# A change to a kernel

A Trainium2 kernel in raw Bass. Each change is traced through the code before it is run; then its result is given, and at the end why.

## The inputs

From the reference program:

~~~python
kernel_name = 'mk_xattn_ffn_d2_seqx_r4_6a32d1'
~~~

The reference program's inputs, by name, type and shape:

~~~text
x: float32 [2, 1024, 256]
ctx_1024: float32 [2, 154, 256]
fside_BxSxS2_0: float32 [2, 1024, 154]
mask_BxSxS2_ik0: int32 [2, 1024, 154]
L0_xattn_wq: float32 [256, 256]
L0_xattn_bq: float32 [256]
L0_xattn_wk: float32 [256, 256]
L0_xattn_bk: float32 [256]
L0_xattn_wv: float32 [256, 256]
L0_xattn_bv: float32 [256]
L0_xattn_wo: float32 [256, 256]
L0_xattn_bo: float32 [256]
L0_ffn_gate_w: float32 [8, 256]
L0_ffn_wg: float32 [8, 1024, 256]
L0_ffn_wu: float32 [8, 1024, 256]
L0_ffn_wd: float32 [8, 256, 1024]
L1_xattn_Wq: float32 [256, 256]
L1_xattn_bq: float32 [256]
L1_xattn_Wk: float32 [256, 256]
L1_xattn_bk: float32 [256]
L1_xattn_Wv: float32 [256, 256]
L1_xattn_bv: float32 [256]
L1_xattn_beta_risk: float32 []
L1_xattn_beta_prio: float32 []
L1_xattn_beta_impl: float32 []
L1_ffn_Wg: float32 [8, 256]
L1_ffn_W1: float32 [8, 256, 1024]
L1_ffn_W2: float32 [8, 512, 256]
~~~

## The kernel

This version passes the check below. Parts that the changes do not touch are left out, as marked.

~~~python
from contextlib import ExitStack
import concourse.bass as bass
from concourse import mybir
ALU = mybir.AluOpType
ACT = mybir.ActivationFunctionType
AX = mybir.AxisListType.X
F32, F16, BF16 = mybir.dt.float32, mybir.dt.float16, mybir.dt.bfloat16
I32, U32 = mybir.dt.int32, mybir.dt.uint32
P = 128
D = 256
KC = D // P
H = 16
DK = D // H
B = 2
E = 8
TOP = 2
N = 2048
NT = N // P
GT = 4
NG = NT // GT
GW = GT * P
SK = 154
KM = P
KR = SK - KM
QW = 32
VW = 2 * DK + 1
PENALTY = -1e30
BLK = 256
REGION = N + BLK
MAXBLK = N * TOP // BLK + E
AHEAD = MAXBLK + 2
TB_ROW, TB_PAD = 16, 48
TB_FULL = 64
CH = 1024
STAGES = 3
FAR = 1 << 20
SE = SK + E
DE = D + E
EPS = 1e-5
RW = 2 * D + 8
TOKEN, SECOND, GAIN, FIRST = range(D, D + 4)
class Chain:
    def __init__(self, eng, sem):
        self.eng, self.sem, self.n = eng, sem, 0
    def __call__(self, ins):
        self.n += 1
        ins.then_inc(self.sem, 1)
    def settle(self):
        self.eng.wait_ge(self.sem, self.n)
def two_layers(nc, a, out):
    with ExitStack() as ctx:
        def sb(name, shape, dt=F32):
            return ctx.enter_context(nc.sbuf_tensor(name, shape, dt))
        sems = {}
        def S(name):
            if name not in sems:
                sems[name] = ctx.enter_context(nc.semaphore(name))
            return sems[name]
        ps = ctx.enter_context(nc.psum_tensor("ps", [P, 8, 512], F32))
        psh = ps[:, :, :].bitcast(F16)
        psb = ps[:, :, :].bitcast(BF16)
        rows = nc.dram_tensor("rows", (E * REGION, RW // 2), F32, kind="Internal").ap()
        q_out = nc.dram_tensor("q_out", (NG, 2, D, GW), F16, kind="Internal").ap()
        k_out = nc.dram_tensor("k_out", (B, 2, D, SK), F16, kind="Internal").ap()
        attended = nc.dram_tensor("attended", (N, D), F32, kind="Internal").ap()
        WS = 6144
# ... lines 67 to 73 left out
        def part(arena, at, shape, dt=F32, rows=P):
            size = 1
            for n in shape[1:]:
                size *= n
            width = size * (1 if dt in (F16, BF16) else 2)
            v = arena[0:rows, at:at + width]
            if dt != F16:
                v = v.bitcast(dt)
            if len(shape) > 2:
                names = "abcdef"[:len(shape) - 1]
                v = v.rearrange("p (" + " ".join(names) + ") -> p " + " ".join(names), **dict(zip(names[1:], shape[2:])))
            return v, at + width
# ... lines 86 to 232 left out
        L = [Layer(), Layer()]
# ... lines 234 to 252 left out
        def weighed(t, a, b):
            return ps[:, (6, 7, 0, 1)[t], a:b]
        def q_bank(g):
            return 6 if g == 1 else 2
        def out_bank(g):
            return 2 if g == NG - 1 else 6
        L[0].chunks = [(a[w], 1024 * i, 2048 * n + 1024 * i) for n, w in enumerate(("wg", "wu", "wd")) for i in range(2)]
        L[1].chunks = [(a["W1"], 0, 0), (a["W1"], 1024, 1024), (a["W2"], 0, 2048)]
        def wait_counted(eng, sem, value):
            eng.wait_ge(sem, value)
            eng.sem_inc(S("counted"), 1)
# ... lines 264 to 273 left out
            def load_masks(g):
                b, q0 = g // 2, (g % 2) * GW
                sp.dma_start(mask_raw[:, :, :], a["mask"][g * GW:(g + 1) * GW, :].rearrange("(t p) s -> p t s", p=P)).then_inc(S("ld_mask"), 16)
                sp.dma_start(maskT_raw[:, :], a["maskT"][b, 0:KM, q0:q0 + GW]).then_inc(S("ld_mask"), 16)
                sp.dma_start(maskR_raw[0:KR, :], a["maskT"][b, KM:SK, q0:q0 + GW]).then_inc(S("ld_mask"), 16)
# ... lines 279 to 332 left out
            def keep_rows(l, g, signal):
                sp.dma_start(l.sums[g * GW:(g + 1) * GW, :].rearrange("(t p) d -> p t d", p=P), x[:, g * GT:(g + 1) * GT, :]).then_inc(S(signal), 16)
            def added(l):
                total = sp.value_load(table[l.n][0:1, 8:9], min_val=1, max_val=MAXBLK)
                wait_counted(sp, S(l.r + "_added"), total + 1)
            def fetch(l, e, n):
                src, col, _ = l.chunks[n]
                k = len(l.chunks)
                if isinstance(e, int):
                    if e * k + n >= STAGES:
                        sp.wait_ge(S(f"w_ready{l.n}"), e * k + n - STAGES + 1)
                    w = src[e]
                else:
                    sp.wait_ge(S(f"w_ready{l.n}"), e * k + n - STAGES + 1)
                    w = src[bass.ds(e, 1), :, :].rearrange("e p n -> (e p) n")
                sp.dma_start(stage[:, n % STAGES, :], w[:, col:col + CH]).then_inc(S(f"staged_{n}"), 16)
            def clear_padding(l):
                def clear(e, signal):
                    row = sp.value_load(table[l.n][0:1, bass.ds(e + TB_PAD, 1)], min_val=0, max_val=E * REGION - BLK)
                    sp.dma_start(rows[bass.ds(row, BLK), :].rearrange("(p s) d -> p (s d)", p=P),
                                 zeros[:, :]).then_inc(S(signal), 16)
                sp.wait_ge(S(l.r + "_table"), 1)
                clear(0, l.r + "_padded_first")
                with sp.Fori(1, E) as e:
                    clear(e, l.r + "_padded")
# ... lines 358 to 465 left out
            def low_parts(l, e, slot, chunks):
                k = len(l.chunks)
                for n in chunks:
                    at = l.chunks[n][2]
                    pool.wait_ge(S(f"w_hi{l.n}"), e * k + n + 1)
                    w = l.w(slot)
                    pool.tensor_tensor(w[:, 1, at:at + CH], stage[:, n % STAGES, :], w[:, 0, at:at + CH],
                                       ALU.subtract).then_inc(S(f"w_ready{l.n}"), 1)
# ... lines 474 to 504 left out
            def rest_of_experts(l):
                pool.wait_ge(S(l.r + "_kept"), 16 * NG)
                pool.wait_ge(S(l.r + "_table"), 1)
                with pool.Fori(0, E - 1) as e:
                    add_results(l, e)
                add_results(l, E - 1)
            def power(c, t0, n):
                ch(pool.tensor_scalar(var_p[:, 0:n], mv[c][:, t0:t0 + n, 1], EPS, None, ALU.add))
                ch.settle()
                return pool.tensor_tensor(ry[c][:, t0:t0 + n], var_p[:, 0:n], minus_half[:, 0:n], ALU.pow)
            def scale_and_shift(c, g):
                tg = slice(g * GT, (g + 1) * GT)
                pool.wait_ge(S(c + "_mv"), g + 1)
                ch(power(c, g * GT, GT))
                ch.settle()
                ch(pool.tensor_tensor(shift_p[:, :], mv[c][:, tg, 0], ry[c][:, tg], ALU.mult))
                ch.settle()
                pool.tensor_scalar(nb[c][:, tg], shift_p[:, :], -1.0, None, ALU.mult).then_inc(S(c + "_nb"), 1)
                pool.wait_ge(S(c + "_nb"), g + 1)
            def scatter(l, g):
                r = l.r
                pool.wait_ge(S(r + "_xp"), g + 1)
                pool.wait_ge(S(r + "_slot"), g + 1)
                for t in range(GT):
                    if l.n == 1 and t == 2 and g + 1 < NG:
                        scale_and_shift("r1", g + 1)
                    for k in range(TOP):
                        pool.indirect_dma_start(
                            out=rows, out_offset=bass.IndirectOffsetOnAxis(ap=slot_s[:, g * GT + t, k:k + 1], axis=0),
                            in_=beside_row[g % l.held][:, t, :], in_offset=None, bounds_check=E * REGION - 1,
                            oob_is_err=False).then_inc(S(f"{r}_scattered{g % 2}"), 16)
            def number_rows(l, g):
                ch(pool.iota(beside_row[g % l.held][:, :, TOKEN].bitcast(I32), pattern=[[P, GT]], base=g * GW, channel_multiplier=1))
# ... lines 538 to 575 left out
        def _(pe):
            def mm(o, l, r, start, stop, **kw):
                return pe.matmul(o, l, r, start=start, stop=stop, **kw)
            def project_keys(wn, ctxT, bank):
                for b in range(B):
                    for oc in range(KC):
                        for kc in range(KC):
                            last = mm(ps[:, bank + b, oc * SK:(oc + 1) * SK], w_sb[wn][:, kc, oc * P:(oc + 1) * P], ctxT[:, b, kc, :], kc == 0, kc == 1)
                last.then_inc(S("kv_ps"), 1)
            def project_values(wn, ctxT, bank):
                for b in range(B):
                    for kc in range(KC):
                        mm(ps[:, bank, b * D:(b + 1) * D], ctxT[:, b, kc, 0:KM], w_sb[wn][:, kc, :], kc == 0, kc == 1)
                    for kc in range(KC):
                        rest, rows_of = (ctxR[:, b, kc, :, :].rearrange("p a j -> p (a j)"), P) if wn == "wv" else (ctxT[:, b, kc, KM:SK], KR)
                        last = mm(ps[0:rows_of, bank + 1, b * D:(b + 1) * D], rest, w_sb[wn][:, kc, :], kc == 0, kc == 1)
                last.then_inc(S("kv_ps"), 1)
            def turn(c, g, src, bank=0, done=None):
                pe.wait_ge(S(c + "_ln"), done or g + 1)
                for kc in range(KC):
                    for t in range(GT):
                        last = pe.transpose(ps[:, bank + kc, t * P:(t + 1) * P], src[:, t, kc * P:(kc + 1) * P], ident[:, :])
                last.then_inc(S(c + "_xT_ps"), 1)
            def project_q(c, g, w, bank=2):
                pe.wait_ge(S(c + "_xT"), g + 1)
                for oc in range(KC):
                    for kc in range(KC):
                        last = mm(ps[:, bank + oc, :], w[:, kc, oc * P:(oc + 1) * P], xT[:, kc, :], kc == 0, kc == 1)
                last.then_inc(S(c + "_q_ps"), 1)
# ... lines 605 to 626 left out
            def turn_max(g):
                pe.wait_ge(S("a0_nm"), g + 1)
                if 1 <= g < NG - 1:
                    pe.wait_ge(S("a0_qlo"), KC * (g + 2))
                for t in range(GT):
                    last = pe.transpose(psb[QW:QW + 2 * H, 2, t * P:(t + 1) * P], nm[:, t, :], identb[:, :])
                last.then_inc(S("a0_mT_ps"), 1)
# ... lines 634 to 666 left out
                    for h in range(8):
                        mm(o[:, h, :], p_hi[:, 8 * j + h, tk], v_ext[:, b, 8 * j + h, :], h == 0, False, skip_group_check=True)
                        mm(o[:, h, 0:DK + 1], p_lo[:, 8 * j + h, tk], v_ext[:, b, 8 * j + h, 0:DK + 1], False, False, skip_group_check=True)
                    for r in range(2):
                        q = 2 * j + r
                        mm(o[:, 4 * r:4 * r + 4, :], p_hi[:, H + q, tk], v_rem[:, b, q, :, :], False, False, skip_group_check=True)
                        last = mm(o[:, 4 * r:4 * r + 4, 0:DK + 1], p_lo[:, H + q, tk], v_rem[:, b, q, :, 0:DK + 1], False, r == 1, skip_group_check=True)
                last.then_inc(S("a0_o_ps"), 1)
            def turn_out(g, j):
                pe.wait_ge(S("a0_on"), 4 * g + 2 * j + 2)
                if j == 0 and g < NG - 1:
                    pe.wait_ge(S("a0_oev"), 4 * (g + 1))
                for t in range(2):
                    for kc in range(KC):
                        last = pe.transpose(ps[:, out_bank(g), t * D + kc * P:t * D + (kc + 1) * P], o_n[:, 2 * j + t, kc * P:(kc + 1) * P], ident[:, :])
                last.then_inc(S("a0_oT_ps"), 1)
            def project_out(g, j):
                pe.wait_ge(S("a0_oT"), 2 * g + j + 1)
                if j:
                    pe.wait_ge(S("a0_x"), 2 * g + j)
                elif g == 0:
                    pe.wait_ge(S("ld_w"), 4 * 16)
                    pe.wait_ge(S("bo_set"), 1)
                for t in range(2):
                    o = ps[:, out_bank(g) + 1, t * D:(t + 1) * D]
                    for kc in range(KC):
                        mm(o, oT[:, t, kc * P:(kc + 1) * P], w_sb["wo"][:, kc, :], kc == 0, False)
                    last = mm(o, onesb[:, :], bo3[:, :], False, True)
                last.then_inc(S("a0_op_ps"), 1)
            def turn_rows(g, tiles, bank):
                pe.wait_ge(S("a0_x"), 2 * g + tiles.stop // 2)
                for kc in range(KC):
                    for t in tiles:
                        last = pe.transpose(ps[:, bank + kc, t * P:(t + 1) * P], x[:, g * GT + t, kc * P:(kc + 1) * P], ident[:, :])
                last.then_inc(S("r0_xT_ps"), 1)
            def route_rows(g, tiles, turned):
                pe.wait_ge(S("r0_xT"), turned)
                for t in tiles:
                    for kc in range(KC):
                        last = mm(L[0].lg(g)[:, t * E:(t + 1) * E], xT[:, kc, t * P:(t + 1) * P], gate[:, 0, kc, :], kc == 0, kc == 1)
                if tiles.stop == GT:
                    last.then_inc(S("r0_lg_ps"), 1)
            def route_positions(l, g):
                pe.wait_ge(S(l.r + "_sel"), g + 1)
                if l.n and g:
                    pe.wait_ge(S("r1_slot"), g)
                    pe.wait_ge(S("r1_lg"), g + 1)
                o, sels = l.pos(g), selb[:, :, :].rearrange("p t e -> p (t e)")
                mm(o, earlier[:, :], sels, True, False)
                for n in range(1, GT):
                    mm(o[:, n * E:GT * E], onesb[:, :], sels[:, 0:(GT - n) * E], False, False)
                mm(o.rearrange("p (t e) -> p t e", e=E), onesb[:, :], cumb[:, g, :].unsqueeze(1).broadcast_to([P, GT, E]),
                   False, True).then_inc(S(l.r + "_pos_ps"), 1)
            def route_counts(l):
                pe.wait_ge(S(l.r + "_slot"), NG)
                mm(l.pos(NG - 1)[:, 0:E], onesb[:, :], cumb[:, NG, :], True, True).then_inc(S(l.r + "_cnt_ps"), 1)
            pe.wait_ge(S("ld_k"), 5 * 16)
            project_keys("wk", ctxT, 4)
            pe.wait_ge(S("ld_v"), 2 * 16)
            pe.wait_ge(S("ctx_rep"), 1)
            project_values("wv", ctxT, 6)
            pe.wait_ge(S("ld_wq"), 16)
            turn("a0", 0, xln, done=2)
            project_q("a0", 0, w_sb["wq"])
            for n in range(12):
                score_max(0, n)
                if n == 2:
                    pe.wait_ge(S("k_split"), B)
                    turn("a0", 1, xln, 4, done=3)
                if n == 5:
                    pe.wait_ge(S("kv_done"), 1)
                    project_q("a0", 1, w_sb["wq"], q_bank(1))
            turn_max(0)
            for g in range(NG):
                more = g + 1 < NG
                for u in range(20):
                    score(g, u)
                    if more and 1 <= u < 13:
                        score_max(g + 1, u - 1)
                    if g and u == 2:
                        turn_out(g - 1, 0)
                    if g and u == 5:
                        project_out(g - 1, 0)
                        turn_out(g - 1, 1)
                    if g and u == 9:
                        project_out(g - 1, 1)
                    if g + 2 < NG and u == 13:
                        pe.wait_ge(S("a0_mx"), 12 * (g + 1) + 11)
                        turn("a0", g + 2, xln, done=g + 4)
                    if g and u == 14:
                        turn_rows(g - 1, range(GT), 6)
                    if g + 2 < NG and u == 16:
                        pe.wait_ge(S("a0_mx"), 12 * (g + 2))
                        project_q("a0", g + 2, w_sb["wq"])
                    if g == 0 and u == 17:
                        pe.wait_ge(S("ld_w"), 4 * 16)
                        for n in range(2):
                            for kc in range(KC):
                                last = mm(ps[:, 6, n * E:(n + 1) * E], mean[:, :], gate[:, n, kc, :], kc == 0, kc == 1)
                        last.then_inc(S("kv_ps"), 1)
                if g:
                    route_rows(g - 1, range(GT), g)
                weigh_values(g, 0)
                weigh_values(g, 1)
                if more:
                    turn_max(g + 1)
                else:
                    turn_out(g, 0)
                weigh_values(g, 2)
                if g:
                    route_positions(L[0], g - 1)
                if not more:
                    project_out(g, 0)
                weigh_values(g, 3)
            turn_out(NG - 1, 1)
            pe.wait_ge(S("a0_oev"), 4 * NG - 1)
            turn_rows(NG - 1, range(0, 2), 4)
            project_out(NG - 1, 1)
            route_rows(NG - 1, range(0, 2), NG)
            turn_rows(NG - 1, range(2, GT), 4)
            route_rows(NG - 1, range(2, GT), NG + 1)
            route_positions(L[0], NG - 1)
            route_counts(L[0])
            def experts(l):
                r, tb, pairs = l.r, table[l.n], l.pairs
                def turn_block(g):
                    pe.wait_ge(S(r + "_xraw"), g * 16 + 16)
                    for hf in range(2):
                        for part in range(4):
                            last = pe.transpose(psh[:, 6, part * BLK + hf * P:part * BLK + (hf + 1) * P],
                                                x_raw[:, hf, part * P:(part + 1) * P], identh[:, :])
                    last.then_inc(S(r + "_xbT_ps"), 1)
                def one_block(g, wh, wl, width):
                    pe.wait_ge(S(r + "_xbT"), g + 1)
                    for j in range(pairs):
                        pe.wait_ge(S(r + "_h32"), g * pairs + j + 1)
                        for which, col in enumerate((l.gate_col, l.up_col)):
                            for i in range(2):
                                o = ps[:, 2 * (j % 2) + which, i * BLK:i * BLK + width]
# ... lines 806 to 865 left out
            def project_weighed_values():
                pe.wait_ge(S("ld_v1"), 2 * 16)
                pe.wait_ge(S("folded"), 4)
                for b in range(B):
                    for rem in range(2):
                        for kc in range(KC):
                            rows_of, n = (ctx1[:, b, kc, KM:SK], KR) if rem else (ctx1[:, b, kc, 0:KM], P)
                            mm(ps[0:n, 2 + rem, b * D:(b + 1) * D], rows_of, w_sb["Wv"][:, kc, :], kc == 0, kc == 1)
                        for kc in range(KC):
                            rows_of, n = (ctx1[:, b, kc, KM:SK], KR) if rem else (ctx1[:, b, kc, 0:KM], P)
                            last = mm(ps[0:n, 1, (2 * rem + b) * E:(2 * rem + b + 1) * E], rows_of, gate_v[:, kc, :], kc == 0, kc == 1)
                last.then_inc(S("kv_ps"), 1)
            def turn_tokens(g):
                if g:
# ... lines 880 to 890 left out
            def score_tokens(g):
                pe.wait_ge(S("t1_out"), g + 1)
                if g:
                    pe.wait_ge(S("a1_att"), g)
                for t in range(GT):
                    for kc in range(KC):
                        last = mm(ps[:, 2 + t // 2, (t % 2) * SE:(t % 2 + 1) * SE], xTs[g % 2][:, kc, t * P:(t + 1) * P], folded[:, g // 2, kc, :], kc == 0, kc == 1)
                last.then_inc(S("a1_s_ps"), 1)
            def turn_weights(g):
                pe.wait_ge(S("a1_p"), GT * (g + 1))
                if g:
                    pe.wait_ge(S("a1_plo"), g)
                for t in range(GT):
                    pe.transpose(ps[:, 4, t * P:(t + 1) * P], att[:, g % 2, t, 0:KM], ident[:, :])
                for t in range(GT):
                    last = pe.transpose(ps[0:KR, 5, t * P:(t + 1) * P], att[:, g % 2, t, KM:SK], ident[:, :])
                last.then_inc(S("a1_pT_ps"), 1)
# ... lines 908 to 949 left out
        def _(act):
            def x_evac(c, g, dst, bank=0):
                act.wait_ge(S(c + "_xT_ps"), g + 1)
                act.copy(dst[:, :, :], ps[:, bank:bank + 2, :]).then_inc(S(c + "_xT"), 1)
            def q_parts(g):
                act.wait_ge(S("a0_q_ps"), g + 1)
                if g:
                    act.wait_ge(S("q_sent"), 32 * g)
                for oc in range(KC):
                    act.activation(q_hi[:, oc, :], ps[:, q_bank(g) + oc, :], ACT.Identity, bias=bcol["bq"][:, oc:oc + 1]).then_inc(S("a0_qhi"), 1)
            def gates(l, g):
                act.wait_ge(S(l.r + "_d"), g + 1)
                act.activation(ev[:, :], dv[:, :], ACT.Exp).then_inc(S(l.r + "_e"), 1)
            def high_part(l, e, slot, n):
                at = l.chunks[n][2]
                act.wait_ge(S(f"staged_{n}"), (e + 1 + l.n * E) * 16)
                act.copy(l.w(slot)[:, 0, at:at + CH], stage[:, n % STAGES, :]).then_inc(S(f"w_hi{l.n}"), 1)
            def normalise(c, g, done, tiles=range(GT)):
                act.wait_ge(S(c + "_nb"), done)
                for t in tiles:
                    n = g * GT + t
                    ins = act.activation(xln[:, t, :], x[:, n, :], ACT.Identity, bias=nb[c][:, n:n + 1], scale=ry[c][:, n:n + 1])
                    if c != "a0" or t == GT - 1:
                        ins.then_inc(S(c + "_ln"), 1)
            def normalise_rows(g):
                act.wait_ge(S("a0_xT_ps"), min(g + 3, NG))
                act.wait_ge(S("r0_xp"), g)
                normalise("r0", g, g + 1)
            def rows_turned(g, tiles, bank, turned):
                cols = slice(tiles.start * P, tiles.stop * P)
                act.wait_ge(S("r0_xT_ps"), turned)
                act.copy(xT[:, :, cols], ps[:, bank:bank + 2, cols]).then_inc(S("r0_xT"), 1)
            def out_turned(g, j):
                act.wait_ge(S("a0_oT_ps"), 2 * g + j + 1)
                if j:
                    act.wait_ge(S("a0_op_ps"), 2 * g + j)
                act.copy(oT[:, :, :], ps[:, out_bank(g), :]).then_inc(S("a0_oT"), 1)
            def low_outputs(g, t):
                n, at = 4 * g + t, 4 + 2 * (t % 2)
                act.wait_ge(S("a0_o_ps"), n + 1)
                if n:
                    act.wait_ge(S("a0_oev"), n)
                else:
                    act.wait_ge(S("k_sent"), 16 * KC * B)
                    act.wait_ge(S("bo_set"), 1)
                act.copy(o_lo[:, :, :, :], ps[:, at:at + 2, 0:8 * VW].rearrange("p b (h v) -> p b h v", v=VW)[:, :, :, DK + 1:VW]).then_inc(S("a0_olo"), 1)
            def maxima_turned(g):
                act.wait_ge(S("a0_mT_ps"), g + 1)
                act.copy(edge[QW:QW + 2 * H, g, :], psb[QW:QW + 2 * H, 2, 0:GW]).then_inc(S("a0_mT"), 1)
# ... lines 999 to 1061 left out
            for kc in range(KC):
                act.activation(w_sb["Wq"][:, kc, :], w_sb["Wq"][:, kc, :], ACT.Identity, bias=wq_mean[:, kc:kc + 1]).then_inc(S("keys_out"), 1)
            act.wait_ge(S("kv_ps"), 4)
            act.wait_ge(S("ld_kv1"), 7 * 16)
            for b in range(B):
# ... lines 1067 to 1075 left out
                def load(g):
                    row = act.value_load(tb[0:1, bass.ds(g + TB_ROW, 1)], min_val=0, max_val=E * REGION - BLK)
                    act.dma_start(x_raw[:, :, :].bitcast(F32), rows[bass.ds(row, BLK), :].rearrange("(h p) d -> p h d", p=P)).then_inc(S(r + "_xraw"), 16)
                def one_block(g, coming=None):
                    def split(step):
                        if coming:
                            for n in l.beside[step]:
                                high_part(l, *coming, n)
# ... lines 1084 to 1103 left out
                def blocks_of(e, coming=None):
                    first = act.value_load(tb[0:1, bass.ds(e, 1)], min_val=0, max_val=MAXBLK - 1)
                    end = act.value_load(tb[0:1, bass.ds(e + 1, 1)], min_val=1, max_val=MAXBLK)
                    if coming:
                        one_block(first, coming)
                        with act.If(end - first - 1):
                            with act.Fori(first + 1, end) as g:
                                one_block(g)
                    else:
                        with act.Fori(first, end) as g:
                            one_block(g)
# ... lines 1115 to 1132 left out
            def tokens_turned(g):
                act.wait_ge(S("t1_ps"), g + 1)
                if g >= 2:
                    act.wait_ge(S("a1_s_ps"), g - 1)
                act.copy(xTs[g % 2][:, :, :], ps[:, 0:2, :]).then_inc(S("t1_out"), 1)
            def exponentials(g):
                act.wait_ge(S("a1_nm"), g + 1)
                for t in range(GT):
                    act.activation(att[:, g % 2, t, 0:SK], att[:, g % 2, t, 0:SK], ACT.Exp, bias=mx1[:, g % 2, t:t + 1],
                                   accum_out=den1[:, g % 2, t:t + 1]).then_inc(S("a1_p"), 1)
            def weights_turned(g):
                act.wait_ge(S("a1_pT_ps"), g + 1)
                if g:
                    act.wait_ge(S("a1_o_ps"), g)
                act.copy(pT[:, 0, :], ps[:, 4, :]).then_inc(S("a1_pT"), 1)
                act.copy(pTr[0:KR, 0, :], ps[0:KR, 5, :]).then_inc(S("a1_pT"), 1)
            def tokens_normalised(g):
                if g:
                    act.wait_ge(S("r1_xp"), g)
                normalise("r1", g, g + 1)
                act.wait_ge(S("r1_ln"), GT * (g + 1))
                act.copy(xps[g][:, :, 0:D], xln[:, :, :]).then_inc(S("r1_xhi"), 1)
            def coming_high_parts(e):
                for n in range(len(L[1].chunks)):
                    high_part(L[1], e, e, n)
# ... lines 1158 to 1180 left out
        def _(dve):
            ch = Chain(dve, S("dve_step"))
            def moments(c, t0, n):
                for t in range(n):
                    ch(dve.bn_stats(stats[:, t, :], x[:, t0 + t, :]))
                ch.settle()
                for t in range(n):
                    ch(dve.bn_aggr(mv[c][:, t0 + t, :], stats[:, t, :]))
                ch.settle()
            def moments_for_gpsimd(c, t0, n, done):
                for t in range(n):
                    ch(dve.bn_stats(stats[:, t, :], x[:, t0 + t, :]))
                ch.settle()
                for t in range(n):
                    ins = dve.bn_aggr(mv[c][:, t0 + t, :], stats[:, t, :])
                    if t < n - 1:
                        ch(ins)
                ins.then_inc(S(c + "_mv"), 1)
                dve.wait_ge(S(c + "_mv"), done)
            def low_part_of(l, e, slot, n):
                at, w = l.chunks[n][2], l.w(slot)
                dve.wait_ge(S(f"w_hi{l.n}"), e * len(l.chunks) + n + 1)
                dve.tensor_tensor(w[:, 1, at:at + CH], stage[:, n % STAGES, :], w[:, 0, at:at + CH], ALU.subtract).then_inc(S(f"w_ready{l.n}"), 1)
            def coming_low_parts(e):
                for n in range(len(L[1].chunks)):
                    low_part_of(L[1], e, e, n)
# ... lines 1207 to 1222 left out
            def scale_and_shift(c, t0, n):
                ch(inverse_root(c, t0, n))
                ch.settle()
                dve.scalar_tensor_tensor(nb[c][:, t0:t0 + n], mv[c][:, t0:t0 + n, 0], -1.0, ry[c][:, t0:t0 + n],
                                         ALU.mult, ALU.mult).then_inc(S(c + "_nb"), 1)
            dve.wait_ge(S("consts"), 1)
            ch(dve.tensor_tensor(le[:, :, :], iota8[:, :].unsqueeze(1).broadcast_to([P, 8, 8]),
                                 iota8[:, :].unsqueeze(2).broadcast_to([P, 8, 8]), ALU.is_le))
            ch(dve.tensor_reduce(head_of[:, :], ident[:, :].rearrange("p (h d) -> p h d", d=DK), AX, ALU.max))
            ch(dve.tensor_reduce(quad_of[:, :], ident[:, :].rearrange("p (a j) -> p a j", j=QW)[:, :, 0:KR], AX, ALU.max))
            ch(dve.tensor_tensor(m16[:, :], ident[:, QW:QW + H], ident[:, QW + H:QW + 2 * H], ALU.add))
            ch.settle()
            ch(dve.tensor_copy(msel[:, :, :], m16[:, :].unsqueeze(2).broadcast_to([P, H, P])))
            ch(dve.tensor_tensor(mselr[:, :, :], m16[:, :].unsqueeze(2).broadcast_to([P, H, QW]),
                                 ident[:, 0:QW].unsqueeze(1).broadcast_to([P, H, QW]), ALU.add))
            dve.memset(v_ext[:, :, :, DK:DK + 1], 1.0).then_inc(S("v_blanks"), 1)
            dve.wait_ge(S("v_blanks"), 2)
            dve.wait_ge(S("ld_k"), 5 * 16)
            for b in range(B):
                for kc in range(KC):
                    ins = dve.tensor_copy(ctxR[:, b, kc, :, 0:KR], ctxT[:, b, kc, KM:SK].unsqueeze(1).broadcast_to([P, 4, KR]))
                    if (b, kc) != (B - 1, KC - 1):
                        ch(ins)
            ins.then_inc(S("ctx_rep"), 1)
            dve.wait_ge(S("ld_x0"), 16)
            moments("a0", 0, GT)
            scale_and_shift("a0", 0, GT)
            dve.wait_ge(S("a0_nb"), 1)
            for t in range(2):
                ins = dve.tensor_scalar(xln[:, t, :], x[:, t, :], mv["a0"][:, t, 0:1], ry["a0"][:, t:t + 1], ALU.subtract, ALU.mult)
                if t == 0:
                    ch(ins)
            ins.then_inc(S("a0_ln"), 1)
            def key_parts(b):
                for oc in range(KC):
                    kp, bk, kt = ps[:, 4 + b, oc * SK:(oc + 1) * SK], bcol["bk"][:, oc:oc + 1], k_parts[b]
                    ch(dve.tensor_scalar(kt[:, oc, 0, :], kp, bk, None, ALU.add))
                    ch.settle()
                    ins = dve.scalar_tensor_tensor(kt[:, oc, 1, :], kp, bk, kt[:, oc, 0, :], ALU.add, ALU.subtract)
                    if oc == 0:
                        ch(ins)
                ins.then_inc(S("k_split"), 1)
            def key_blocks(b, oc):
                hs = slice(8 * oc, 8 * oc + 8)
                ins = dve.tensor_tensor(k_blk[:, b, hs, :], k_parts[b][:, oc, 0, :].unsqueeze(1).broadcast_to([P, 8, SK]),
                                        head_of[:, :].unsqueeze(2).broadcast_to([P, 8, SK]), ALU.mult)
                if oc == KC - 1:
                    ins.then_inc(S("keys_set"), 1)
                else:
                    ch(ins)
            def value_parts(b, rem):
                vh = v_tmp[:, :].rearrange("p (h d) -> p h d", d=DK)
                to = v_rem[:, b].rearrange("p q a v -> p (q a) v") if rem else v_ext[:, b]
                ch(dve.tensor_tensor(v_tmp[:, :], ps[:, 6 + rem, b * D:(b + 1) * D], brow["bv"][:, :], ALU.add))
                ch.settle()
                if rem:
                    quads = quad_of[:, :].unsqueeze(1)
                    v4 = v_tmp[:, :].rearrange("p (q a d) -> p q a d", a=4, d=DK)
                    ch(dve.tensor_tensor(v4, v4, quads.unsqueeze(3).broadcast_to([P, 4, 4, DK]), ALU.mult))
                    ch(dve.tensor_copy(v_rem[:, b, :, :, DK], quads.broadcast_to([P, 4, 4])))
                    ch.settle()
                ch(dve.tensor_copy(to[:, :, 0:DK], vh))
                ch.settle()
                ins = dve.tensor_tensor(to[:, :, DK + 1:VW], vh, to[:, :, 0:DK], ALU.subtract)
                if b and rem:
                    ins.then_inc(S("kv_done"), 1)
                else:
                    ch(ins)
                    ch.settle()
            dve.wait_ge(S("kv_ps"), 1)
            key_parts(0)
            dve.wait_ge(S("k_split"), 1)
            for oc in range(KC):
                key_blocks(0, oc)
            key_parts(1)
            dve.wait_ge(S("kv_ps"), 2)
            for n in range(4):
                value_parts(n // 2, n % 2)
            dve.wait_ge(S("ld_x1"), 16)
            moments("a0", GT, GT)
            scale_and_shift("a0", GT, GT)
            def repeat_columns():
                dve.wait_ge(S("ld_kv1"), 7 * 16)
                ch(dve.tensor_copy(bq_rep[:, :, :], bcol["Bq"][:, :].unsqueeze(2).broadcast_to([P, KC, P])))
                dve.tensor_copy(bv_rep[:, :, :], bcol["BvT"][:, :].unsqueeze(2).broadcast_to([P, KC, P])).then_inc(S("folded"), 1)
            def folded_keys():
                dve.wait_ge(S("kv_done"), 2)
                ch(dve.tensor_copy(folded[:, :, :, SK:SE], gate[:, 1, :, :].unsqueeze(1).broadcast_to([P, B, KC, E])))
                dve.wait_ge(S("fold_ps"), 1)
                for b in range(B):
                    ins = dve.tensor_scalar(folded[:, b, :, 0:SK], ps[:, 4 + b, 0:KC * SK].rearrange("p (k s) -> p k s", s=SK), float(D) ** -0.5, None, ALU.mult)
                    if b == 0:
                        ch(ins)
                ins.then_inc(S("folded"), 1)
                dve.wait_ge(S("fold_ps"), 2)
                dve.tensor_scalar(shift[:, :, :].rearrange("p b s -> p (b s)"), ps[:, 0, 0:B * SK], float(D) ** -0.5, None,
                                  ALU.mult).then_inc(S("folded"), 1)
                ch(dve.tensor_copy(gate_b[:, :], ps[:, 0, B * SK + KC * E:B * SK + (KC + 1) * E]))
                ch.settle()
                dve.tensor_copy(gate_v[:, :, :].rearrange("p k e -> p (k e)"), ps[:, 0, B * SK:B * SK + KC * E]).then_inc(S("folded"), 1)
            def weighed_value_parts():
                dve.wait_ge(S("ld_v1"), 2 * 16)
                dve.wait_ge(S("kv_ps"), 5)
                for rem, to, n in ((0, v_hl, P), (1, v_rest, KR)):
                    ch(dve.tensor_tensor(v_sum[0:n, :, 0:D], ps[0:n, 2 + rem, :].rearrange("p (b d) -> p b d", b=B),
                                         brow["Bv"][0:n, :].unsqueeze(1).broadcast_to([n, B, D]), ALU.add))
                    ch(dve.tensor_tensor(v_sum[0:n, :, D:DE], ps[0:n, 1, 2 * rem * E:2 * (rem + 1) * E].rearrange("p (b e) -> p b e", b=B),
                                         gate_b[0:n, :].unsqueeze(1).broadcast_to([n, B, E]), ALU.add))
                    ch.settle()
                    ch(dve.tensor_copy(to[0:n, :, 0, :], v_sum[0:n, :, :]))
                    ch.settle()
                    ins = dve.tensor_tensor(to[0:n, :, 1, :], v_sum[0:n, :, :], to[0:n, :, 0, :], ALU.subtract)
                    if rem == 0:
                        ch(ins)
                        ch.settle()
                ins.then_inc(S("kv_done"), 1)
            def q_low(g):
                for oc in range(KC):
                    dve.wait_ge(S("a0_qhi"), 2 * g + oc + 1)
                    if g and oc == 0:
                        dve.wait_ge(S("q_sent"), 32 * g)
                    dve.scalar_tensor_tensor(q_lo[:, oc, :], ps[:, q_bank(g) + oc, :], bcol["bq"][:, oc:oc + 1], q_hi[:, oc, :],
                                             ALU.add, ALU.subtract).then_inc(S("a0_qlo"), 1)
            def head_outputs(g, t):
                n, at = 4 * g + t, 4 + 2 * (t % 2)
                o = ps[:, at:at + 2, 0:8 * VW].rearrange("p b (h v) -> p b h v", v=VW)
                dve.wait_ge(S("a0_olo"), n + 1)
                if n:
                    dve.wait_ge(S("a0_on"), n)
                ch(dve.tensor_tensor(o_sum[:, :, :, :], o[:, :, :, 0:DK], o_lo[:, :, :, :], ALU.add))
                dve.reciprocal(rden[:, :, :], o[:, :, :, DK]).then_inc(S("a0_oev"), 1)
                dve.wait_ge(S("a0_oev"), n + 1)
                on = o_n[:, t, :].rearrange("p (h d) -> p h d", d=DK)
                dve.tensor_tensor(on, o_sum[:, :, :, :].rearrange("p b h d -> p (b h) d"),
                                  rden[:, :, :].rearrange("p b h -> p (b h)").unsqueeze(2).broadcast_to([P, H, DK]), ALU.mult).then_inc(S("a0_on"), 1)
            def maximum(g, n):
                t, h0, at = n // 3, (n % 3) * 6, 2 * (n % 2)
                dve.wait_ge(S("a0_s_ps"), 12 * g + n + 1)
                if n % 3 < 2:
                    v = ps[:, at:at + 2, 0:3 * SK].rearrange("p b (h s) -> p b h s", s=SK)
                    dve.tensor_reduce(mx[:, t, h0:h0 + 6].rearrange("p (b h) -> p b h", b=2), v, AX, ALU.max).then_inc(S("a0_mx"), 1)
                else:
                    ch(dve.tensor_reduce(mx[:, t, h0:h0 + 3], ps[:, at, 0:3 * SK].rearrange("p (h s) -> p h s", s=SK), AX, ALU.max))
                    dve.tensor_reduce(mx[:, t, h0 + 3:h0 + 4], ps[:, at + 1, 0:SK].unsqueeze(1), AX, ALU.max).then_inc(S("a0_mx"), 1)
            def negate(g):
                dve.wait_ge(S("a0_mx"), 12 * (g + 1))
                if g:
                    dve.wait_ge(S("a0_mT_ps"), g)
                ch(dve.tensor_scalar(nm[:, :, 0:H], mx[:, :, :], -1.0, None, ALU.mult))
                ch.settle()
                dve.scalar_tensor_tensor(nm[:, :, H:2 * H], mx[:, :, :], -1.0, nm[:, :, 0:H], ALU.mult, ALU.subtract).then_inc(S("a0_nm"), 1)
            def update(g, j):
                dve.wait_ge(S("a0_op_ps"), 2 * g + j + 1)
                n = 4 * g + 2 * j
                dve.tensor_tensor(x[:, n:n + 2, :], x[:, n:n + 2, :], ps[:, out_bank(g) + 1, :].rearrange("p (t d) -> p t d", t=2), ALU.add).then_inc(S("a0_x"), 1)
            def take_logits(l, g):
                dve.wait_ge(S(l.r + "_lg_ps"), g + 1)
                dve.tensor_copy(lg[:, :, :].rearrange("p t e -> p (t e)"), l.lg(g)).then_inc(S(l.r + "_lg"), 1)
            def difference(l, g):
                dve.tensor_tensor(dv[:, :], dv[:, :], ry[l.r][:, g * GT:(g + 1) * GT], ALU.mult).then_inc(S(l.r + "_d"), 1)
# ... lines 1383 to 1404 left out
                ch(dve.tensor_copy(selb[:, :, :], sel[:, :, :]))
                ch(dve.tensor_reduce(gsum[:, :], sel[:, :, :].rearrange("p t e -> p e t"), AX, ALU.add))
                ch.settle()
                dve.tensor_tensor(cumb[:, g + 1, :], cumb[:, g, :], gsum[:, :], ALU.add).then_inc(S(r + "_sel"), 1)
            def place(l, g):
                r = l.r
                tg = slice(g * GT, (g + 1) * GT)
                dve.wait_ge(S(r + "_pos_ps"), g + 1)
                pos = l.pos(g).rearrange("p (t e) -> p t e", e=E)
                ch(dve.tensor_tensor(ohp[:, tg, :, :], oh[:, tg, :, :], pos.unsqueeze(2).broadcast_to([P, GT, TOP, E]), ALU.mult))
                ch.settle()
                ch(dve.tensor_reduce(posk[:, :, :], ohp[:, tg, :, :], AX, ALU.add))
                dve.wait_ge(S(r + "_e"), g + 1)
                ch(dve.tensor_scalar(dn[:, :], ev[:, :], 1.0, None, ALU.add))
                ch.settle()
                if g >= l.held:
                    dve.wait_ge(S(f"{r}_scattered{g % 2}"), 16 * GT * TOP * (g // 2))
                beside = beside_row[g % l.held]
                ch(dve.reciprocal(dn[:, :], dn[:, :]))
                ch(dve.tensor_copy(beside[:, :, FIRST], idxf[:, tg, 0]))
                to = slot_s[:, tg, :] if l.n == 0 else slotf[:, tg, :]
                if l.n:
                    ch(dve.tensor_scalar(drop[:, :, :], posk[:, :, :], float(l.cap), None, ALU.is_ge))
                ch(dve.scalar_tensor_tensor(to, idxf[:, tg, :], float(REGION), posk[:, :, :], ALU.mult, ALU.add))
                ch.settle()
                ch(dve.tensor_tensor(beside[:, :, SECOND], dn[:, :], ev[:, :], ALU.mult))
                if l.n:
                    ch(dve.scalar_tensor_tensor(slot_s[:, tg, :], drop[:, :, :], float(FAR), slotf[:, tg, :], ALU.mult, ALU.add))
                ch.settle()
                dve.tensor_tensor(beside[:, :, GAIN], dn[:, :], beside[:, :, SECOND], ALU.subtract).then_inc(S(r + "_slot"), 1)
            def count(l):
                r, tb = l.r, table[l.n]
                ch(dve.memset(tb[:, :], 0))
                dve.wait_ge(S(r + "_cnt_ps"), 1)
                ch(dve.tensor_scalar(cnt[:, :], l.pos(NG - 1)[:, 0:E], float(l.cap), None, ALU.min))
                ch.settle()
                ch(dve.tensor_tensor(over[:, :, :], cnt[:, :].unsqueeze(2).broadcast_to([P, E, 7]),
                                     thr[:, :].unsqueeze(1).broadcast_to([P, E, 7]), ALU.is_gt))
                ch.settle()
                ch(dve.tensor_reduce(nblk[:, :], over[:, :, :], AX, ALU.add))
                ch.settle()
                ch(dve.tensor_scalar(nblk[:, :], nblk[:, :], 1.0, None, ALU.add))
                ch.settle()
                ch(dve.tensor_tensor(lem[:, :, :], le[:, :, :], nblk[:, :].unsqueeze(1).broadcast_to([P, E, E]), ALU.mult))
                ch.settle()
                ch(dve.tensor_reduce(blk_end[:, :], lem[:, :, :], AX, ALU.add))
                ch.settle()
                ch(dve.tensor_tensor(blk_passed[:, :, :], iota[:, :].unsqueeze(2).broadcast_to([P, AHEAD, E]),
                                     blk_end[:, :].unsqueeze(1).broadcast_to([P, AHEAD, E]), ALU.is_ge))
                be = blk_end[0:1, :]
                ch(dve.tensor_copy(tb[0:1, 1:9], be))
                ch(dve.tensor_tensor(passed[:, :, :], iota[0:1, :].unsqueeze(2).broadcast_to([1, AHEAD, E]),
                                     be.unsqueeze(1).broadcast_to([1, AHEAD, E]), ALU.is_ge))
                ch(dve.tensor_scalar(skipped[:, :], nblk[0:1, :], float(-BLK), float(REGION), ALU.mult, ALU.add))
                ch(dve.scalar_tensor_tensor(room[:, :], nblk[0:1, :], float(BLK), cnt[0:1, :], ALU.mult, ALU.subtract))
                ch(dve.tensor_scalar(in_use[:, :], iota[0:1, :], blk_end[0:1, 7:8], None, ALU.is_lt))
                ch(dve.scalar_tensor_tensor(tb[0:1, TB_PAD:TB_PAD + E], iota8[0:1, :], float(REGION), cnt[0:1, :], ALU.mult, ALU.add))
                ch.settle()
                ch(dve.tensor_tensor(passed[:, :, :], passed[:, :, :], skipped[:, :].unsqueeze(1).broadcast_to([1, AHEAD, E]), ALU.mult))
                ch.settle()
                ch(dve.tensor_scalar(room[:, :], room[:, :], float(P), None, ALU.is_ge))
                ch(dve.tensor_reduce(row_of[:, :], passed[:, :, :], AX, ALU.add))
                ch.settle()
                ch(dve.scalar_tensor_tensor(row_of[:, :], iota[0:1, :], float(BLK), row_of[:, :], ALU.mult, ALU.add))
                ch.settle()
                ch(dve.tensor_tensor(tb[0:1, TB_FULL:TB_FULL + E], be, room[:, :], ALU.subtract))
                dve.tensor_tensor(tb[0:1, TB_ROW:TB_ROW + AHEAD], row_of[:, :], in_use[:, :], ALU.mult).then_inc(S(r + "_table"), 1)
                dve.tensor_reduce(expert_of[:, :], blk_passed[:, :, :], AX, ALU.add).then_inc(S(r + "_share"), 1)
            q_low(0)
            for n in range(12):
                maximum(0, n)
            negate(0)
            q_low(1)
            for g in range(NG):
                more = g + 1 < NG
                for u in range(20):
                    dve.wait_ge(S("a0_phi"), 20 * g + u + 1)
                    dve.tensor_tensor(p_lo[:, u, :], e_ring[:, u % 4, :], p_hi[:, u, :], ALU.subtract).then_inc(S("a0_plo"), 1)
                    if more and u < 12:
                        maximum(g + 1, u)
                    if more and u == 12:
                        negate(g + 1)
                    if g == 0 and u in (1, 2):
                        dve.wait_ge(S(f"ld_x{u + 1}"), 16)
                        moments("a0", (u + 1) * GT, GT)
                    if g == 0 and u == 3:
                        scale_and_shift("a0", 2 * GT, 2 * GT)
                    if g == 0 and u in (14, 16):
                        key_blocks(1, (u - 14) // 2)
                    if g == 0 and u == 19:
                        dve.wait_ge(S("kv_ps"), 3)
                        dve.tensor_tensor(gate[:, :, :, :], gate[:, :, :, :],
                                          ps[:, 6, 0:2 * E].rearrange("p (n e) -> p n e", n=2).unsqueeze(2).broadcast_to([P, 2, KC, E]),
                                          ALU.subtract).then_inc(S("kv_done"), 1)
                    if g and u == 5:
                        update(g - 1, 0)
                    if g and u == 9:
                        update(g - 1, 1)
                    if g and u == 12:
                        dve.wait_ge(S("a0_x"), 2 * g)
                        moments("r0", (g - 1) * GT, GT)
                    if g and u == 14:
                        scale_and_shift("r0", (g - 1) * GT, GT)
                    if g + 2 < NG and u == 18:
                        q_low(g + 2)
                head_outputs(g, 0)
                if g:
                    choose(L[0], g - 1)
                head_outputs(g, 1)
                head_outputs(g, 2)
                if g:
                    place(L[0], g - 1)
                if not more:
                    update(g, 0)
                head_outputs(g, 3)
            dve.wait_ge(S("a0_x"), 2 * NG - 1)
            moments("r0", (NG - 1) * GT, 2)
            update(NG - 1, 1)
            dve.wait_ge(S("a0_x"), 2 * NG)
            moments("r0", (NG - 1) * GT + 2, 2)
            scale_and_shift("r0", (NG - 1) * GT, GT)
            choose(L[0], NG - 1)
            place(L[0], NG - 1)
            repeat_columns()
            count(L[0])
            def experts(l):
                r, pairs = l.r, l.pairs
                dve.wait_ge(S(r + "_table"), 1)
                dve.sem_inc(S(r + "_h"), 2)
                dve.sem_inc(S(r + "_h32"), 2)
                def turned(g):
                    dve.wait_ge(S(r + "_xbT_ps"), g + 2)
                    dve.tensor_copy(xbT[:, :, :, :].rearrange("p a b c -> p (a b c)"), psh[:, 6, :]).then_inc(S(r + "_xbT"), 1)
                    own = carried[:, bass.ds(g, 1), :, :].rearrange("p b h d -> p (b h) d")
                    wait_counted(dve, S(r + "_share"), g + 1)
                    dve.scalar_tensor_tensor(share[:, :], raw[:, :, FIRST], expert_of[:, bass.ds(g, 1)], raw[:, :, GAIN], ALU.is_equal,
                                             ALU.mult).then_inc(S(r + "_share"), 1)
                    dve.tensor_copy(own[:, :, 1].bitcast(I32), raw[:, :, TOKEN].bitcast(I32))
                    wait_counted(dve, S(r + "_share"), g + 2)
                    dve.tensor_tensor(own[:, :, 0], share[:, :], raw[:, :, SECOND], ALU.add).then_inc(S(r + "_carried"), 1)
                raw = x_raw[:, :, :].bitcast(F32)
                def low_part(e, slot, n):
                    low_part_of(l, e, slot, n)
# ... lines 1548 to 1568 left out
                def blocks_of(e, coming=None):
                    first = dve.value_load(table[l.n][0:1, bass.ds(e, 1)], min_val=0, max_val=MAXBLK - 1)
                    end = dve.value_load(table[l.n][0:1, bass.ds(e + 1, 1)], min_val=1, max_val=MAXBLK)
                    if coming:
                        one_block(first, coming)
                        with dve.If(end - first - 1):
                            with dve.Fori(first + 1, end) as g:
                                one_block(g)
                    else:
                        with dve.Fori(first, end) as g:
                            one_block(g)
# ... lines 1580 to 1612 left out
            def low_weights(g):
                dve.wait_ge(S("a1_pT"), 2 * (g + 1))
                ch(dve.tensor_tensor(pT[:, 1, :], ps[:, 4, :], pT[:, 0, :], ALU.subtract))
                dve.tensor_tensor(pTr[0:KR, 1, :], ps[0:KR, 5, :], pTr[0:KR, 0, :], ALU.subtract).then_inc(S("a1_plo"), 1)
# ... lines 1617 to 1632 left out
            def gate_difference(g):
                dve.wait_ge(S("r1_nb"), g + 1)
                difference(L[1], g)
            def low_rows(g):
                dve.wait_ge(S("r1_xhi"), g + 1)
                dve.tensor_tensor(xps[g][:, :, D:2 * D], xln[:, :, :], xps[g][:, :, 0:D], ALU.subtract).then_inc(S("r1_xp"), 1)
# ... lines 1639 to 1666 left out
def kernel(**inputs):
# ... lines 1668 to 1671 left out
    def by_row_chunk(w):
        e, r, c = w.shape
        return w.reshape(e, r // P, P, c).transpose(0, 2, 1, 3).reshape(e, P, -1)
    def column(b):
        return b.reshape(KC, P).T
# ... lines 1677 to 1696 left out
    for name, v in laid.items():
        v = np.ascontiguousarray(v)
        arrays["in_" + name] = v
        a[name] = nc.dram_tensor("in_" + name, v.shape, mybir.dt.from_np(v.dtype), kind="ExternalInput").ap()
    out = nc.dram_tensor("out_x", (N, D), F32, kind="ExternalOutput").ap()
# ... lines 1702 to 1705 left out
~~~

## The check

Each version is built for the chip and then run in the instruction-level simulator with its race detector on. The run must end, and the outputs must be finite and agree with the reference within bounds. A version can fail by a data race, a semaphore race, a deadlock, NaN or inf, wrong values, a read of memory that it has not written, or a refusal by the build. The simulator fills memory that was never written with NaN and refuses most reads of bytes that still belong to an earlier tile.

## Change 1, to the kernel above

~~~diff
--- before.py
+++ after.py
@@ -733,7 +733,7 @@
                 if n == 2:
                     pe.wait_ge(S("k_split"), B)
                     turn("a0", 1, xln, 4, done=3)
-                if n == 5:
+                if n == 8:
                     pe.wait_ge(S("kv_done"), 1)
                     project_q("a0", 1, w_sb["wq"], q_bank(1))
             turn_max(0)
@@ -1295,9 +1295,6 @@
             for oc in range(KC):
                 key_blocks(0, oc)
             key_parts(1)
-            dve.wait_ge(S("kv_ps"), 2)
-            for n in range(4):
-                value_parts(n // 2, n % 2)
             dve.wait_ge(S("ld_x1"), 16)
             moments("a0", GT, GT)
             scale_and_shift("a0", GT, GT)
@@ -1471,8 +1468,13 @@
                 dve.tensor_tensor(tb[0:1, TB_ROW:TB_ROW + AHEAD], row_of[:, :], in_use[:, :], ALU.mult).then_inc(S(r + "_table"), 1)
                 dve.tensor_reduce(expert_of[:, :], blk_passed[:, :, :], AX, ALU.add).then_inc(S(r + "_share"), 1)
             q_low(0)
+            dve.wait_ge(S("kv_ps"), 2)
+            value_parts(0, 0)
             for n in range(12):
                 maximum(0, n)
+                if n in (2, 5, 7):
+                    part = (2, 5, 7).index(n) + 1
+                    value_parts(part // 2, part % 2)
             negate(0)
             q_low(1)
             for g in range(NG):
~~~

### Trace

1. Hunks, in order.
 - PE: `if n == 5` becomes `if n == 8`. It guards `pe.wait_ge(S("kv_done"), 1)` and `project_q("a0", 1, ..., q_bank(1))`, which writes banks 6 and 7.
 - DVE: `dve.wait_ge(S("kv_ps"), 2)` and four `value_parts` calls leave the place between `key_parts(1)` and `ld_x1`.
 - DVE: after `q_low(0)` come that wait and `value_parts(0, 0)`. Further parts follow maximum 2, 5 and 7. They touch banks 6, 7, `v_tmp`, `v_ext`, `v_rem`, `dve_step`, `kv_done`.

2. Are all four parts still run once? `(2, 5, 7).index(n) + 1` gives n=2 → 1 → (0,1); n=5 → 2 → (1,0); n=7 → 3 → (1,1). With (0,0) ahead of the loop the set and order are the old ones. Only (1,1) meets `if b and rem`, so `kv_done` rises to 1 once, after maximum 7.

3. Can PE overwrite banks 6/7 while DVE reads them? `project_values("wv", ctxT, 6)` fills 6 and 7 and increments `kv_ps` to 2, which DVE awaits. `turn("a0", 0, xln, done=2)` uses banks 0, 1 and the first `project_q` banks 2, 3. Score maxima are read from `at = 2 * (n % 2)` and `at + 1`, so 0–3; the body of score_max is left out. The turn at n=2 names banks 4, 5. The next printed write to 6/7 is the moved `project_q`, behind `kv_done` ≥ 1. In (1,1) each earlier operation is settled before the final subtract that increments `kv_done`, so that wait covers every read of the banks. The Trainium skill's PSUM page makes two engines on the same bank and quadrant a collision; here they are on different banks or separated by the semaphore.

4. Does the later wait close a cycle? DVE at n=7 needs `a0_s_ps` = 8, so score_max(0,7), then runs (1,1). PE issues score_max 0 to 7 without `kv_done`; after score_max(0,8) it waits for it. With two bank pairs, score_max 8 would need maximum 6, which DVE finishes before 7. At n=8 DVE may wait for score_max 8, already issued before the PE wait. For the last trip, PE goes on with 9, 10, 11 and DVE takes them in turn. An n=5 wait would have blocked score 6 and 7; the move to 8 removes that.

5. Can `q_low(0)`, now ahead of the value work, wait on something behind it? It needs `a0_qhi` 1 and 2 from ACT, which follow `a0_q_ps` = 1. PE reaches that through `ctx_rep`, `a0_ln` 2 and `a0_xT` 1, whose printed DVE producers all precede. No printed ACT wait there names `kv_done`. The start of the ACT and SP streams is left out.

6. The moved block also carried settles; does anything rely on them? After `key_parts(1)` now comes `moments("a0", GT, GT)`, writing `stats`; the former moments ended settled. `key_blocks(1, oc)` later reads `k_parts[1][:, oc, 0, :]`, and each such write is settled inside `key_parts`. The unsettled final low-part write goes to part 1, which `key_blocks` does not read.

7. Hazards inside the interleaving: (0,0), (0,1), (1,0) end with `ch(ins)` and `ch.settle()`, so the next write of `v_tmp` is ordered after the last read. Maximum 2 and 5 add one `ch` reduce into `mx`, disjoint by name, and the next settle counts it. In (1,1) the final read of `v_tmp` has no printed DVE writer after it. `v_ext` blanks and `brow["bv"]` are waited for by `v_blanks` 2 earlier and by PE's `ld_v` wait behind `kv_ps` 2.

8. Do readers of the values come earlier than the writes now? weigh_values on PE is called after the twelve-score loop, past the n=8 `kv_done` wait, so `v_ext` and `v_rem` are complete. `kv_done` 2 still comes from the gate update at g=0, u=19, after the first increment on DVE.

9. Does group 1's query arrive in time? Its banks are written at n=8; ACT's `q_parts(1)` follows `a0_q_ps` 2, and DVE asks for it in `q_low(1)` only after all maxima and `negate(0)`. PE passes n=8 independently of that, since `kv_done` precedes. `turn("a0", 1, ...)` at n=2 depends on `k_split` 2 and `a0_nb` 2, both issued before the loop.

10. The arena layout is left out, so overlap of `v_tmp` with another buffer cannot be checked. On the printed lines nothing fails. The riskiest access is the DVE read of banks 6/7 as late as n=7, closed by `pe.wait_ge(S("kv_done"), 1)` before `project_q`. The forecast is a pass.

Verdict before the run: it passes the check (chance of passing: 85 in 100).

### Result

The version passed the check. It also gave the right result on a Trainium2 chip.

## Why change 1 passed

A near version deadlocked:

~~~text
DeadlockException: Deadlock detected!
simulate(): machine quiescent with 29 timeline(s) still parked — deadlock:
  core 0 I-107: parked on SemWait { wait: SyncWait { sync_type: semaphore, id: 111, ant_name: Some("a0_qhi"), wait_mode: sem_ge_imm, wait_value: Some(4), wait_reg: None }, receive_overhead_ns: 0 }
  core 0 I-11088: parked on SemWait { wait: SyncWait { sync_type: semaphore, id: 183, ant_name: Some("a0_s_ps"), wait_mode: sem_ge_imm, wait_value: Some(7), wait_reg: None }, receive_overhead_ns: 7 }
[cut]
~~~

From that version to this one:

~~~diff
--- before.py
+++ after.py
@@ -734,5 +734,5 @@
                     pe.wait_ge(S("k_split"), B)
                     turn("a0", 1, xln, 4, done=3)
-                if n == 5:
+                if n == 8:
                     pe.wait_ge(S("kv_done"), 1)
                     project_q("a0", 1, w_sb["wq"], q_bank(1))
@@ -1469,14 +1469,12 @@
                 dve.tensor_reduce(expert_of[:, :], blk_passed[:, :, :], AX, ALU.add).then_inc(S(r + "_share"), 1)
             q_low(0)
+            dve.wait_ge(S("kv_ps"), 2)
+            value_parts(0, 0)
             for n in range(12):
                 maximum(0, n)
-                if n == 2:
-                    dve.wait_ge(S("kv_ps"), 2)
-                    value_parts(0, 0)
-                if n == 5:
-                    value_parts(0, 1)
-                    value_parts(1, 0)
+                if n in (2, 5, 7):
+                    part = (2, 5, 7).index(n) + 1
+                    value_parts(part // 2, part % 2)
             negate(0)
-            value_parts(1, 1)
             q_low(1)
             for g in range(NG):
~~~

The change could most easily have broken in a ring between PE and DVE. PE stops at `pe.wait_ge(S("kv_done"), 1)`, and the first increment of `kv_done` comes from `value_parts(1, 1)`. DVE reaches that call after `maximum(0, 7)`, which waits for `a0_s_ps` = 12·0+7+1 = 8. With the guard at `if n == 8:`, `score_max(0, n)` has been issued for n = 0 to 8 before PE waits, so nine scores are ahead of the wait and eight are needed.

The near version stopped PE at n = 5, after six scores, and put `value_parts(1, 1)` behind `negate(0)`, which needs all twelve maxima. Its message fits: one instruction is parked on `a0_s_ps` ≥ 7, the wait of `maximum(0, 6)`. The other, on `a0_qhi` ≥ 4, likely wants the group-1 queries that `project_q("a0", 1, ...)` never produced. The printed lines do not show which engine that is, and the rest of the message is cut. Both differing places matter: moving only the PE guard, or only the part calls, would still leave a ring (not run).

The rule comes from the code: a wait must not stand before the work that its increment needs. The version also gave the right result on a chip.

The trace in hindsight. Step 4 decided it, and step 3 closed the bank risk. Recounted: the parts run as (0,0), (0,1), (1,0), (1,1); `kv_done` gets its first increment after `maximum(0, 7)`; `a0_s_ps` 8 is met by scores 0 to 7. Step 4's remark that an n=5 wait would block scores 6 and 7 matches the near version's parked wait for 7. Steps 3 and 4 rested on left-out score_max: its banks and its need of maximum 6 are inferred from the reads in `maximum`. Step 5 rested on left-out starts of ACT and SP, and step 10 on the arena layout. The pass settles for the simulator that these hold no ring, and no overlap that does harm, in this run, and the chip run agrees.

To carry over. When work that releases a semaphore is moved into a loop paced by another engine, count how many iterations that engine issues before it waits on the semaphore, and check that they cover every wait in front of the release.
